# A change to a kernel

A Trainium2 kernel in raw Bass. Each change is traced through the code before it is run; then its result is given, and at the end why.

## The inputs

From the reference program:

~~~python
kernel_name = 'mk_adaln_ffn_d2_seqx_r8_c5d1bc'
~~~

The reference program's inputs, by name, type and shape:

~~~text
x: float32 [64, 32, 512]
cond_128: float32 [64, 128]
fside_S_0: float32 [32]
L0_cond_W0: float32 [128, 128]
L0_cond_b0: float32 [128]
L0_cond_W1: float32 [128, 128]
L0_cond_b1: float32 [128]
L0_cond_W2: float32 [128, 8]
L0_cond_b2: float32 [8]
L0_cond_weight: float32 [8, 32, 32, 1]
L0_cond_bias_k: float32 [8, 32]
L0_ffn_gate_w: float32 [8, 512]
L0_ffn_base_w: float32 [512, 512]
L0_ffn_base_b: float32 [512]
L0_ffn_lora_A: float32 [8, 16, 512]
L0_ffn_lora_B: float32 [8, 512, 16]
L1_cond_weight: float32 [32, 8, 9]
L1_cond_c_weight: float32 [32, 128]
L1_ffn_router_w: float32 [4, 512]
L1_ffn_A: float32 [4, 16, 512]
L1_ffn_B: float32 [4, 512, 16]
~~~

## The kernel

This version passes the check below. Parts that the changes do not touch are left out, as marked.

~~~python
from contextlib import ExitStack
import concourse.bass as bass
from concourse import mybir
F32 = mybir.dt.float32
F32R = mybir.dt.float32r
ALU = mybir.AluOpType
ACT = mybir.ActivationFunctionType
AX_X = mybir.AxisListType.X
P = 128
G = 4
TG = 4
C = 32
BT = P // C
D = 512
DC = D // P
NB = 64
TT = G * TG
TOK = TG * P
# ... lines 19 to 24 left out
LG = ER0 + E0
WX = LG + D
HX = LG + P
PJ = ER1 + E1
QE, QO = 5, 4
NE, NO = QE * PJ, QO * PJ
TAPS = QE + QO
KB = 32 + K0
SCALE0 = 32.0 / 16.0
# ... lines 34 to 40 stand in the diff
        def sem(name):
            return ctx.enter_context(nc.semaphore(name))
        ident = sb("ident", [P, P])
        ones = sb("ones", [P, P])
        ones_r = sb("ones_r", [P, P], F32R)
# ... lines 46 to 51 left out
        lgw_s = sb("lgw_s", [P, DC, LG])
        x1T = sb("x1T", [P, 2, DC, TOK])
        x1_flat = x1T[:, :, :, :].rearrange("p a c n -> p a (c n)")
        wT_s = x1_flat[:, 0, :].rearrange("p (c o) -> p c o", c=DC)
        az_s = x1_flat[:, 1, 0:4 * NE].rearrange("p (m h e) -> p m h e", m=2, h=2)
        lbT_s = x1_flat[:, 1, 4 * NE:4 * NE + D]
# ... lines 58 to 81 left out
        attT = sb("attT", [K0, NB])
        mixT = sb("mixT", [P, TT, BT, C])
        mixbias = sb("mixbias", [P, TT])
# ... lines 85 to 91 stand in the diff
        xw_l = sb("xw_l", [P, DC, WX], F32R)
        base_h, base_l = xw_h[:, :, LG:WX], xw_l[:, :, LG:WX]
        lb_h = sb("lb_h", [P, D], F32R)
        lb_l = sb("lb_l", [P, D], F32R)
        sw_h = sb("sw_h", [P, 2, NE], F32R)
        sw_l = sb("sw_l", [P, 2, NE], F32R)
        uw_h = sb("uw_h", [P, 2, NE], F32R)
        uw_l = sb("uw_l", [P, 2, NE], F32R)
        vw_h = sb("vw_h", [P, 2, NO], F32R)
        vw_l = sb("vw_l", [P, 2, NO], F32R)
# ... lines 102 to 105 left out
        xT_s = sb("xT_s", [P, 2, DC, TOK])
        xTh = sb("xTh", [P, DC, TOK], F32R)
        xTl = sb("xTl", [P, DC, TOK], F32R)
        xp = sb("xp", [P, TG, WX])
        lgs, p0 = xp[:, :, 0:LG], xp[:, :, LG:WX]
        lw = sb("lw", [P, TG, ER0])
        lwTh = sb("lwTh", [P, TOK], F32R)
        lwTl = sb("lwTl", [P, TOK], F32R)
        x1Th = sb("x1Th", [P, DC, TOK], F32R)
        x1Tl = sb("x1Tl", [P, DC, TOK], F32R)
# ... lines 116 to 118 left out
        xsh = sb("xsh", [P, 2, TOK], F32R)
        xsl = sb("xsl", [P, 2, TOK], F32R)
        zh = sb("zh", [P, TG, TAPS, PJ], F32R)
        zl = sb("zl", [P, TG, TAPS, PJ], F32R)
# ... lines 123 to 129 stand in the diff
            return (x1Th, x1Tl) if i < G - 1 else (xTh, xTl)
        def sum_parts(i):
            return (xsh, xsl) if i < G - 1 else (xw_h[:, 0:2, 0:TOK], xw_l[:, 0:2, 0:TOK])
        xs_last = xT_s[:, 0, 0:2, :]
# ... lines 134 to 143 left out
        gate0 = gate_tiles(0, E0)
        gate1 = gate_tiles(1, E1)
        ps = ctx.enter_context(nc.psum_tensor("ps", [P, 8, 512], F32))
        Y = (0, 1, 0, 1)
        DLT = (0, 1, 2, 3)
        DLT_LAST = (4, 5, 0, 1)
        XLG = (0, 1)
        LGM = (6, 0)
# ... lines 152 to 158 stand in the diff
        ctx_b = ps[:, 6, NB:2 * NB]
        attb_b = ps[:, 7, 0:TT * K0]
        psum_b = ps[:, 1, 0:PJ]
        def ring(t, k):
            return RING[(3 * t + "SUV".index(k)) % len(RING)]
        def cols(t):
            return slice(t * P, (t + 1) * P)
        def lg_cols(t):
            return slice(t % 2 * LG, (t % 2 + 1) * LG)
        consts, const_step, ident_ok, out_act, place_step, place_ok, warm_ok, zero_ok = (
            sem(n) for n in ("consts", "const_step", "ident_ok", "out_act", "place_step", "place_ok", "warm_ok", "zero_ok"))
# ... lines 170 to 175 stand in the diff
            sem(n) for n in ("h1_mm", "h1_ok", "h2_mm", "h2_ok", "att_mm", "att_max", "att_exp", "att_inv", "att_ok"))
        attb_mm, attT_mm, attT_ok, prod_ok, agg_ok, mix_ok, mixb_mm, mixb_ok, obc_ok, obc_hi, obc_lo = (
            sem(n) for n in ("attb_mm", "attT_mm", "attT_ok", "prod_ok", "agg_ok", "mix_ok",
                             "mixb_mm", "mixb_ok", "obc_ok", "obc_hi", "obc_lo"))
# ... lines 180 to 187 stand in the diff
                             "lgw_hi", "lgw_lo"))
        gate0_step, dif0_ok, ex0_ok, lw_ok, lwT_mm, lwT_hi, lwT_lo = (
            sem(n) for n in ("gate0_step", "dif0_ok", "ex0_ok", "lw_ok", "lwT_mm", "lwT_hi", "lwT_lo"))
        y_mm, x1_ok, x1_hi, x1_lo, xs_ok, xs_hi, xs_lo = (
            sem(n) for n in ("y_mm", "x1_ok", "x1_hi", "x1_lo", "xs_ok", "xs_hi", "xs_lo"))
        s_mm, u_mm, v_mm, s_ok, ze_ok, zo_ok, ze_hi, zo_hi, ze_lo, zo_lo, z_last = (
            sem(n) for n in ("s_mm", "u_mm", "v_mm", "s_ok", "ze_ok", "zo_ok", "ze_hi", "zo_hi", "ze_lo", "zo_lo", "z_last"))
        pj_mm, pj_ok, gate1_step, dif1_ok, ex1_ok, mw_ok, mwT_mm, mwT_hi, mwT_lo, d_mm, out_ok = (
            sem(n) for n in ("pj_mm", "pj_ok", "gate1_step", "dif1_ok", "ex1_ok", "mw_ok",
# ... lines 197 to 209 left out
        def sum_part(i, n):
            hi, lo = sum_parts(i)
            if i < G - 1:
                pair = x1T[:, i % 2, :, cols(n)].rearrange("p (h s) n -> p h s n", s=2)
                return pair[:, :, 0, :], pair[:, :, 1, :], xs[:, n % 2, :, :], hi[:, :, cols(n)], lo[:, :, cols(n)]
# ... lines 215 to 217 left out
        def _(sp):
            def load_xT(g, c):
                sp.dma_start(xT_s[:, g % 2, c, :], xT[g, :, c, :]).then_inc(xT_in[g % 2][c], 16)
            sp.dma_start(early_s[:, :], early).then_inc(in_early, 16)
# ... lines 222 to 234 stand in the diff
                if g + 2 < G:
                    for c in range(DC):
                        sp.wait_ge(x1_ok, DC * g + c + 1)
                        load_xT(g + 2, c)
                if g:
                    for c in range(DC):
                        sp.wait_ge(out_ok, DC * (g - 1) + c + 1)
                        sp.dma_start(out[g - 1, :, c, :], outb[:, c, :]).then_inc(out_done[c], 16)
            for c in range(DC):
                if c % 2:
                    sp.wait_ge(out_act, c // 2 + 1)
                else:
                    sp.wait_ge(out_ok, DC * (G - 1) + c // 2 + 1)
                sp.dma_start(out[G - 1, :, c, :], outb[:, c, :]).then_inc(out_done[c], 16)
            for c in range(DC):
                sp.wait_ge(out_done[c], 16 * G)
        @block.gpsimd
        def _(pool):
            nc.gpsimd.memset(warm[:, :], 0.0).then_inc(warm_ok, 1)
            nc.gpsimd.memset(ident[:, :], 0.0).then_inc(const_step, 1)
            nc.gpsimd.memset(ones_r[:, :].bitcast(F32), 1.0).then_inc(consts, 1)
            pool.wait_ge(const_step, 1)
            nc.gpsimd.affine_select(out=ident[:, :], in_=ident[:, :], compare_op=ALU.not_equal, fill=1.0,
                                    base=0, pattern=[[-1, P]], channel_multiplier=1).then_inc(consts, 1)
            nc.gpsimd.memset(ones[:, :], 1.0).then_inc(consts, 1)
            nc.gpsimd.memset(lower[:, :, :], 1.0).then_inc(const_step, 1)
            pool.wait_ge(const_step, 2)
            nc.gpsimd.affine_select(out=lower[:, :, :], in_=lower[:, :, :], compare_op=ALU.is_gt, fill=0.0,
                                    base=0, pattern=[[1, E0], [-1, E0]], channel_multiplier=0).then_inc(consts, 1)
            nc.gpsimd.memset(mixT[:, :, :, :].rearrange("p t j o -> p (t j o)"), 0.0).then_inc(zero_ok, 1)
            nc.gpsimd.memset(row_b[:, :].bitcast(F32), 0.0).then_inc(zero_ok, 1)
# ... lines 266 to 274 left out
            def context(g):
                nc.gpsimd.tensor_tensor(pj_ctx[:, :, :], pj_sum[:, :].unsqueeze(1).to_broadcast([P, TG, PJ]),
                                        ctxbias[:, TG * g:TG * (g + 1)].unsqueeze(2).to_broadcast([P, TG, PJ]),
                                        ALU.mult).then_inc(pj_ctx_ok, 1)
            def x_low(g, c):
                pool.wait_ge(x_hi, DC * g + c + 1)
                hi, lo = x_parts(g)
                nc.gpsimd.tensor_tensor(lo[:, c, :], xT_s[:, g % 2, c, :], hi[:, c, :].bitcast(F32),
                                        ALU.subtract).then_inc(x_lo, 1)
            def z_low(p, t):
                pool.wait_ge(ze_hi, TG * p + t + 1)
                nc.gpsimd.tensor_tensor(zl[:, t, 0:QE, :].rearrange("p k e -> p (k e)"), zf[:, t % 2, 0:NE],
                                        zh[:, t, 0:QE, :].bitcast(F32).rearrange("p k e -> p (k e)"),
                                        ALU.subtract).then_inc(ze_lo, 1)
                pool.wait_ge(zo_hi, TG * p + t + 1)
                nc.gpsimd.tensor_tensor(zl[:, t, QE:TAPS, :].rearrange("p k e -> p (k e)"), zf[:, t % 2, NE:NE + NO],
                                        zh[:, t, QE:TAPS, :].bitcast(F32).rearrange("p k e -> p (k e)"),
                                        ALU.subtract).then_inc(zo_lo, 1)
            def x1_low(i, n):
                pool.wait_ge(x1_hi, TG * i + n + 1)
                full, hi, lo = x1_part(i, n)
                nc.gpsimd.tensor_tensor(lo, full, hi.bitcast(F32), ALU.subtract).then_inc(x1_lo, 1)
# ... lines 297 to 318 stand in the diff
                                    tap_h[:, :, :].bitcast(F32).rearrange("p k c -> p (k c)"),
                                    ALU.subtract).then_inc(tap_lo, 1)
            pool.wait_ge(b1_hi, 1)
            nc.gpsimd.tensor_tensor(b1_l[:, :], b1T_s, b1_h[:, :].bitcast(F32), ALU.subtract).then_inc(b1_lo, 1)
# ... lines 323 to 325 left out
            for i in range(1, G):
                p, n = i - 1, i + 1
                if n < G:
                    for c in range(DC):
                        x_low(n, c)
                    if i == 1:
                        pool.wait_ge(ctx_ok, 1)
                        pool.wait_ge(pjsum_ok, 1)
# ... lines 334 to 349 left out
        def _(act):
            act.dma_start(wrep_s[:, :, :], wrep).then_inc(in_wrep, 16)
            act.wait_ge(warm_ok, 1)
            nc.scalar.activation(warm[:, :], warm[:, :], ACT.Gelu)
            def x_high(g, c):
                act.wait_ge(xT_in[g % 2][c], 16 * (g // 2 + 1))
                if g > 1 and c == 0:
                    act.wait_ge(p0_mm, TG * g)
                nc.scalar.activation(x_parts(g)[0][:, c, :], xT_s[:, g % 2, c, :], ACT.Copy).then_inc(x_hi, 1)
            def xl_out(half):
                act.wait_ge(xl_mm, half + 1)
                nc.scalar.activation(lgs[:, 2 * half:2 * half + 2, :],
                                     ps[:, XLG[half], 0:2 * LG].rearrange("p (t e) -> p t e", e=LG),
                                     ACT.Copy).then_inc(xl_ok, 1)
            def xa_out(g, t):
# ... lines 365 to 368 left out
                nc.scalar.activation(xp[:, t, 0:HX], ps[:, P0[t], 0:HX], ACT.Copy).then_inc(xa_ok, 1)
            def p0_out(g, t):
                act.wait_ge(p0_mm, TG * g + t + 1)
                if g == 0:
                    if t == 0:
                        act.wait_ge(agg_ok, 1)
# ... lines 375 to 382 left out
            def z_high(p, t):
# ... lines 384 to 386 left out
                nc.scalar.activation(zh[:, t, 0:QE, :].rearrange("p k e -> p (k e)"), zf[:, t % 2, 0:NE],
                                     ACT.Copy).then_inc(ze_hi, 1)
                act.wait_ge(zo_ok, TG * p + t + 1)
                nc.scalar.activation(zh[:, t, QE:TAPS, :].rearrange("p k e -> p (k e)"), zf[:, t % 2, NE:NE + NO],
                                     ACT.Copy).then_inc(zo_hi, 1)
            def gate_exp(i, g, dif_ok, ex_ok):
                act.wait_ge(dif_ok, i + 1)
                nc.scalar.activation(g["ex"][:, :, :], g["dif"][:, :, :], ACT.Exp).then_inc(ex_ok, 1)
            def lwT_high(i):
                act.wait_ge(lwT_mm, i + 1)
                nc.scalar.activation(lwTh[:, :], ps[:, LWT, :], ACT.Copy).then_inc(lwT_hi, 1)
            def x1_high(i, n):
# ... lines 399 to 406 left out
                nc.scalar.activation(hi, full, ACT.Copy).then_inc(x1_hi, 1)
            def sums_high(i, n):
                act.wait_ge(xs_ok, TG * i + n + 1)
                even, odd, full, hi, lo = sum_part(i, n)
                nc.scalar.activation(hi, full, ACT.Copy).then_inc(xs_hi, 1)
            def mwT_high(p):
                act.wait_ge(mwT_mm, p + 1)
                for a in range(2):
                    nc.scalar.activation(mw_half(mwT, 0, a), mw_half(ps, a, a), ACT.Copy).then_inc(mwT_hi, 1)
            def bias_high(g):
                act.wait_ge(obc_ok, g + 1)
                if g:
                    act.wait_ge(brow_mm, g)
                nc.scalar.activation(row_b[0:K0, :], xs_flat[0:K0, :], ACT.Copy).then_inc(obc_hi, 1)
            def mix_place(g):
                act.wait_ge(agg_ok, MIX_STEPS[g])
                for j in range(BT):
                    rows = slice(j * C, (j + 1) * C)
                    nc.scalar.activation(mixT[rows, TG * g:TG * (g + 1), j, :], agg[rows, TG * g:TG * (g + 1), :],
                                         ACT.Copy).then_inc(mix_ok, 1)
            def base_high(c):
                act.wait_ge(in_base[c], 16)
                nc.scalar.activation(base_h[:, c, :], wT_s[:, c, :], ACT.Copy).then_inc(base_hi, 1)
            act.wait_ge(in_early, 16)
            act.wait_ge(h1_mm, 1)
            nc.scalar.activation(h1T[:, :], ps[:, HID, 0:NB], ACT.Gelu,
                                 bias=early_s[:, A_B0:A_B0 + 1]).then_inc(h1_ok, 1)
            act.wait_ge(h2_mm, 1)
            nc.scalar.activation(h2T[:, :], ps[:, HID, 0:NB], ACT.Gelu,
                                 bias=early_s[:, A_B1:A_B1 + 1]).then_inc(h2_ok, 1)
            act.wait_ge(att_max, 1)
# ... lines 438 to 474 stand in the diff
            act.wait_ge(in_tap, 16)
# ... lines 476 to 481 stand in the diff
                xa_out(1, t)
            bias_high(1)
            act.wait_ge(pjsum_mm, 1)
            nc.scalar.activation(pj_sum[:, :], psum_b, ACT.Copy).then_inc(pjsum_ok, 1)
            for t in range(TG):
                x1_high(0, t)
# ... lines 488 to 498 stand in the diff
                    x_high(n, c)
                for t in range(TG):
                    s_out(p, t)
                    z_high(p, t)
                    x1_high(i, t)
                sums_high(i, 0)
                sums_high(i, 1)
                xa_out(n, 0)
                sums_high(i, 2)
                xa_out(n, 1)
                sums_high(i, 3)
# ... lines 510 to 521 left out
            nc.scalar.activation(ident_r[:, :], ident[:, :], ACT.Copy).then_inc(ident_ok, 1)
# ... lines 523 to 547 left out
            for n, c in enumerate((1, 3)):
                act.wait_ge(d_mm, DC * p + c + 1)
                act.wait_ge(out_done[c], 16 * p)
                nc.scalar.activation(outb[:, c, :], ps[:, DLT_LAST[c], :], ACT.Copy).then_inc(out_act, 1)
        @block.vector
        def _(dve):
            GATE_STEPS = 7
            def gates(i, g, logits, e, scale, step_sem, dif_ok, ex_ok):
# ... lines 556 to 566 left out
                nc.vector.tensor_tensor(g["dif"][:, :, :], logits,
                                        g["top"][:, :].unsqueeze(2).to_broadcast([P, TG, e]),
                                        ALU.subtract).then_inc(dif_ok, 1)
# ... lines 570 to 583 left out
            def mix_sum(step, prod, t0, n):
# ... lines 585 to 588 left out
                nc.vector.reduce_sum(agg[:, t0:t0 + n, :], prod, AX_X).then_inc(agg_ok, 1)
            def mix_half(g, half):
                step = MIX_STEPS[g - 1] + half + 1
                dve.wait_ge(agg_ok, step - 1)
                mix_sum(step, prod_half, TG * g + half * TG // 2, TG // 2)
            def logits(i, t):
                dve.wait_ge(lg_mm, TG * i + 2 * (t // 2) + 2)
                if i == 0:
                    dve.wait_ge(lgsum_ok, 1)
                    dve.wait_ge(mixb_ok, 1)
                nc.vector.scalar_tensor_tensor(out=lgs[:, t, :], in0=lg_sum[:, :], scalar=mixbias[:, TG * i + t:TG * i + t + 1],
                                               in1=ps[:, LGM[t // 2], lg_cols(t)], op0=ALU.mult, op1=ALU.add).then_inc(lg_ok, 1)
            def route0(i):
# ... lines 602 to 605 left out
                nc.vector.tensor_tensor(lw[:, :, :].rearrange("p t (e r) -> p t e r", r=R),
                                        lgs[:, :, 0:ER0].rearrange("p t (e r) -> p t e r", r=R),
                                        gate0["w"][:, :, :].unsqueeze(3).to_broadcast([P, TG, E0, R]),
# ... lines 609 to 615 left out
            def bias_x(i, c):
                dve.wait_ge(brow_mm, i + 1)
                dve.wait_ge(xT_in[i % 2][c], 16 * (i // 2 + 1))
# ... lines 619 to 625 stand in the diff
                dve.wait_ge(y_mm, DC * i + c + 1)
                dve.wait_ge(xb_ok, DC * i + c + 1)
                nc.vector.scalar_tensor_tensor(out=x1T[:, i % 2, c, :], in0=ps[:, Y[c], :],
                                               scalar=side_s[:, S_BB + c:S_BB + c + 1], in1=xT_s[:, i % 2, c, :],
                                               op0=ALU.add, op1=ALU.add).then_inc(x1_ok, 1)
            def z_full(p, t):
# ... lines 632 to 639 left out
                nc.vector.tensor_tensor(zf[:, t % 2, 0:NE], ps[:, ring(t, "U"), 0:NE], s_sb[:, t % 2, :],
                                        ALU.add).then_inc(ze_ok, 1)
                dve.wait_ge(v_mm, TG * p + t + 1)
                nc.vector.tensor_tensor(zf[:, t % 2, NE:NE + NO], ps[:, ring(t, "V"), 0:NO], s_sb[:, t % 2, 0:NO],
                                        ALU.add).then_inc(zo_ok, 1)
            def route1(p):
                dve.wait_ge(pj_mm, p + 1)
                dve.wait_ge(pj_ctx_ok, p + 1)
                nc.vector.tensor_tensor(pj[:, :, :], ps[:, PJB, 0:TG * PJ].rearrange("p (t e) -> p t e", e=PJ),
                                        pj_ctx[:, :, :], ALU.add).then_inc(pj_ok, 1)
# ... lines 650 to 661 left out
            def make_out(p, c):
# ... lines 663 to 665 left out
                nc.vector.tensor_tensor(outb[:, c, :], ps[:, DLT[c], :], x1T[:, p % 2, c, :], ALU.add).then_inc(out_ok, 1)
            def sums(i, n):
# ... lines 668 to 676 left out
                nc.vector.tensor_tensor(full, even, odd, ALU.add).then_inc(xs_ok, 1)
# ... lines 678 to 681 left out
            def x_low(c):
                dve.wait_ge(x_hi, c + 1)
                hi, lo = x_parts(0)
                minus(lo[:, c, :], xT_s[:, 0, c, :], hi[:, c, :]).then_inc(x_lo, 1)
            def base_low(c):
                dve.wait_ge(base_hi, c + 1)
                minus(base_l[:, c, :], wT_s[:, c, :], base_h[:, c, :]).then_inc(base_lo, 1)
# ... lines 689 to 695 left out
            nc.vector.reduce_max(att_m[:, :], ps[0:NB, ATT, 0:K0], AX_X, negate=True).then_inc(att_max, 1)
            dve.wait_ge(att_exp, 1)
            nc.vector.reciprocal(att_r[:, :], att_s[:, :]).then_inc(att_inv, 1)
            dve.wait_ge(att_inv, 1)
            nc.vector.tensor_scalar(att_n[:, :], att_e[:, :], att_r[:, 0:1], None, ALU.mult).then_inc(att_ok, 1)
# ... lines 701 to 715 stand in the diff
                rows = slice(j * C, (j + 1) * C)
                last = nc.vector.tensor_copy(mixbias[rows, :], mixb_b[rows, j:NB:BT])
            last.then_inc(mixb_ok, 1)
            dve.wait_ge(in_side, 16)
            for j in range(BT):
                rows = slice(j * C, (j + 1) * C)
# ... lines 722 to 727 stand in the diff
                logits(0, t)
            dve.wait_ge(consts, 4)
            route0(0)
            bias_low(0)
            dve.wait_ge(lb_hi, 1)
# ... lines 733 to 746 stand in the diff
            dve.wait_ge(agg_ok, MIX_STEPS[G - 1])
            bias_low(1)
            for t in range(TG):
                logits(1, t)
# ... lines 751 to 768 stand in the diff
                    for c in range(DC):
                        make_x1(i, c)
# ... lines 771 to 836 left out
        def _(pe):
            def keep_busy(bank, n):
                for _ in range(n):
                    nc.tensor.matmul(ps[:, bank, 0:2 * P], ones_r[:, :], ones_r[:, :].unsqueeze(1).to_broadcast([P, 2, P]),
                                     start=True, stop=True)
            def hi_lo(dst, stationary, moving, start=True, stop=True):
                n = len(stationary)
                for c in range(n):
                    (sh, sl), (mh, ml) = stationary[c], moving[c]
                    nc.tensor.matmul(dst, sh, mh, start=start and c == 0, stop=False)
                    nc.tensor.matmul(dst, sh, ml, start=False, stop=False)
                    last = nc.tensor.matmul(dst, sl, mh, start=False, stop=stop and c == n - 1)
# ... lines 849 to 863 stand in the diff
                else:
                    pe.wait_ge(xa_ok, TG * (i - 1) + t + 1)
                    if t == 0 and i == 1:
                        pe.wait_ge(xb_ok, DC)
# ... lines 868 to 872 left out
                nc.tensor.matmul(ps[:, LGM[t // 2], lg_cols(t)], mixer(i, t), lgs[:, t, :],
                                 start=True, stop=True).then_inc(lg_mm, 1)
            def x_first(g, t, chunks=range(DC)):
# ... lines 876 to 888 left out
                for c in chunks:
                    pe.wait_ge(x_lo, DC * g + c + 1)
                    last = hi_lo(ps[:, P0[t], 0:HX], [(hi[:, c, cols(t)], lo[:, c, cols(t)])],
                                 [(xw_h[:, c, 0:HX], xw_l[:, c, 0:HX])], start=c == 0, stop=c == DC - 1)
                if chunks[-1] == DC - 1:
                    last.then_inc(xa_mm, 1)
            def x_base(g, t, chunks=range(DC)):
                first = HX if g else LG
                hi, lo = x_parts(g)
                for c in chunks:
                    if g == 0:
                        pe.wait_ge(x_lo, c + 1)
                        pe.wait_ge(base_lo, c + 1)
                    elif c == 0:
                        pe.wait_ge(xa_ok, TG * (g - 1) + t + 1)
                    last = hi_lo(ps[:, P0[t], 0:WX - first], [(hi[:, c, cols(t)], lo[:, c, cols(t)])],
                                 [(xw_h[:, c, first:WX], xw_l[:, c, first:WX])], start=c == 0, stop=c == DC - 1)
                if chunks[-1] == DC - 1:
                    last.then_inc(p0_mm, 1)
            def turn_lw(i):
                pe.wait_ge(lw_ok, i + 1)
                for t in range(TG):
                    last = nc.tensor.transpose(ps[:, LWT, cols(t)], lw[:, t, :], ident[:, :])
                last.then_inc(lwT_mm, 1)
            def mix_base(i, c):
                if c >= 2:
                    pe.wait_ge(x1_ok, DC * i + c - 1)
# ... lines 916 to 922 stand in the diff
                    pe.wait_ge(out_ok, DC * (i - 2) + c + 1)
                if i == 1 and c == 1:
                    pe.wait_ge(pjsum_ok, 1)
                for t in range(TG):
                    pe.wait_ge(p0_ok, TG * i + t + 1)
                    nc.tensor.matmul(ps[:, Y[c], cols(t)], p0[:, t, cols(c)], mixer(i, t), start=t == 0, stop=False)
            def bias_row(i):
                pe.wait_ge(obc_lo, i + 1)
                if i == 0:
                    pe.wait_ge(lwT_lo, 1)
                elif i == 1:
                    pe.wait_ge(prod_ok, MIX_STEPS[G - 1])
                else:
                    pe.wait_ge(mwT_lo, 2 * (i - 1))
                nc.tensor.matmul(ps[:, BROW[i], :], ones_r[0:KB, :], row_b[:, :], start=True, stop=True).then_inc(brow_mm, 1)
            def experts0(i, c):
                if c == 0:
                    pe.wait_ge(lwT_lo, i + 1)
                    if i == 0:
                        pe.wait_ge(lb_lo, 1)
# ... lines 943 to 950 left out
            def project(p, t):
# ... lines 952 to 958 left out
                if p == 0 and t == 0:
                    pe.wait_ge(suv_lo, 3)
# ... lines 961 to 966 left out
                hi_lo(ps[:, ring(t, "S"), 0:NE], [(sum_h[:, h, cols(t)], sum_l[:, h, cols(t)]) for h in range(2)],
                      [(sw_h[:, h, :], sw_l[:, h, :]) for h in range(2)]).then_inc(s_mm, 1)
# ... lines 969 to 978 left out
                hi_lo(ps[:, ring(t, "V"), 0:NO],
                      [(x1_h[:, 2 * h + 1, cols(t)], x1_l[:, 2 * h + 1, cols(t)]) for h in range(2)],
                      [(vw_h[:, h, :], vw_l[:, h, :]) for h in range(2)]).then_inc(v_mm, 1)
            def taps(p):
                if p < G - 1:
                    pe.wait_ge(xb_ok, DC * (p + 2))
                else:
                    pe.wait_ge(mwT_lo, 2 * p)
                for ready, odd, ks in ((ze_lo, False, range(QE)), (zo_lo, True, range(QE, TAPS))):
# ... lines 988 to 992 left out
                    last = hi_lo(ps[:, PJB, 0:TG * PJ], [(tap_h[:, k, :], tap_l[:, k, :]) for k in ks],
                                 [(zh[:, :, k, :], zl[:, :, k, :]) for k in ks], start=not odd, stop=odd)
                last.then_inc(pj_mm, 1)
            def turn_mw(p):
                pe.wait_ge(mw_ok, p + 1)
                for q in range(TG // 2):
                    last = nc.tensor.transpose(ps[:, MWT, q * P:(q + 1) * P],
                                               mw[:, 2 * q:2 * q + 2, :].rearrange("p a e -> p (a e)"), ident[:, :])
                last.then_inc(mwT_mm, 1)
            def experts1(p, c):
# ... lines 1003 to 1020 left out
                nc.tensor.matmul(ps[:, bank, :], b1_l[:, cols(c)], mwT[:, :], start=False, stop=True).then_inc(d_mm, 1)
            def place_x1(c):
# ... lines 1023 to 1029 left out
                for part in x1_parts(G - 1):
                    nc.tensor.matmul(ps[:, DLT_LAST[c], :], ident_r[:, :], part[:, c, :],
                                     start=part is x1_parts(G - 1)[0], stop=False)
            pe.wait_ge(consts, 1)
            keep_busy(4, 12)
# ... lines 1035 to 1089 stand in the diff
                    x_first(1, t, (c,))
# ... lines 1091 to 1109 stand in the diff
                for t in range(TG):
                    project(p, t)
                x_first(n, 0)
# ... lines 1113 to 1116 left out
                x_base(n, 0)
# ... lines 1118 to 1150 left out
def kernel(**inputs):
# ... lines 1152 to 1156 left out
    def by_chunk(m):
        return m.reshape(*m.shape[:-1], 2, P, 2).swapaxes(-1, -2)
    def rows_by_chunk(m):
        return by_chunk(m.T).reshape(-1, DC, P).transpose(2, 1, 0)
    xT = by_chunk(a["x"].reshape(G, TOK, D)).transpose(0, 4, 2, 3, 1).reshape(G, P, DC, TOK)
    early = _np.zeros((P, A_N), _np.float32)
    early[:, A_COND:A_COND + NB] = a["cond_128"].T
    early[:, A_W0:A_W0 + P] = a["L0_cond_W0"]
    early[:, A_W1:A_W1 + P] = a["L0_cond_W1"]
    early[:, A_W2:A_W2 + K0] = a["L0_cond_W2"]
    early[:, A_B0] = a["L0_cond_b0"]
    early[:, A_B1] = a["L0_cond_b1"]
    early[0, A_B2:A_B2 + K0] = a["L0_cond_b2"]
    early[0:K0, A_MB:A_MB + P] = _np.tile(a["L0_cond_bias_k"], (1, BT))
    side = _np.zeros((P, S_N), _np.float32)
    side[:, S_CTX:S_CTX + P] = _np.tile(a["L1_cond_c_weight"].T, (1, BT))
    side[:, S_FS] = _np.tile(a["fside_S_0"], BT)
    side[:, S_BB:S_BB + DC] = by_chunk(a["L0_ffn_base_b"]).reshape(DC, P).T
# ... lines 1175 to 1180 stand in the diff
    rows = _np.concatenate([a["L1_ffn_A"].reshape(ER1, D), a["L1_ffn_router_w"]], 0).T
    padded = _np.zeros((D + 16, PJ), _np.float32)
    padded[4:4 + D] = rows
    az = _np.zeros((P, 2, 2, QE, PJ), _np.float32)
    for m in range(2):
        for h in range(2):
            for q in range(QE):
                first = 2 * (P * h + q) + m
                az[:, m, h, q] = padded[first:first + 2 * P:2]
    tapw = _np.zeros((BT, C, TAPS, BT, C), _np.float32)
    conv = a["L1_cond_weight"]
    CI = conv.shape[1]
    for n in range(TAPS):
        k = 2 * n if n < QE else 2 * (n - QE) + 1
        for g in range(C // CI):
            own = slice(g * CI, (g + 1) * CI)
            for j in range(BT):
# ... lines 1198 to 1204 stand in the diff
        args.append(nc.dram_tensor(f"in_{name}_dram", v.shape, _mybir.dt.from_np(v.dtype), kind="ExternalInput").ap())
    args.append(nc.dram_tensor("out_0_dram", (G, P, DC, TOK), F32, kind="ExternalOutput").ap())
    two_layer_mixer(nc, *args)
    r = _run(nc, [arrays], core_ids=[0])
    o = _np.asarray(r.results[0]["out_0_dram"]).reshape(G, P, 2, 2, TOK)
    return o.transpose(0, 4, 2, 1, 3).reshape(NB, C, D)
~~~

## The check

Each version is built for the chip and then run in the instruction-level simulator with its race detector on. The run must end, and the outputs must be finite and agree with the reference within bounds. A version can fail by a data race, a semaphore race, a deadlock, NaN or inf, wrong values, a read of memory that it has not written, or a refusal by the build. The simulator fills memory that was never written with NaN and refuses most reads of bytes that still belong to an earlier tile. The race detector takes semaphore waits and drains, with what follows from them, as order. Queue order serves between TensorE's matmuls and transposes, except in the row-tile case below; on another engine it does not order a compute instruction's write after an earlier compute instruction's read, whatever the distance. It also counts as data races, when nothing orders them, two engines on one PSUM bank and 32-partition quadrant, reads included; two matmuls from different row tiles of one tiling mode into one bank and quadrant; and two Pool instructions in which different Q7 cores both read or both write the same 16 partitions, the cores being counted from each operand's start partition. A wait on an engine's compute instruction covers its earlier compute instructions. Most reads of SBUF or PSUM bytes last written under another tensor's name are refused, padding included.

## Change 1, to the kernel above

~~~diff
--- before.py
+++ after.py
@@ -34,7 +34,7 @@
 SCALE1 = 16.0 / 16.0 ** 0.5
 A_COND, A_W0, A_W1, A_W2, A_B0, A_B1, A_B2, A_MB, A_N = 0, 64, 192, 320, 328, 329, 330, 338, 466
 S_CTX, S_FS, S_BB, S_N = 0, 128, 129, 133
-def two_layer_mixer(nc: bass.Bass, xT, early, wrep, lgw, wT, lbT, az, tapw, b1T, side, out):
+def two_layer_mixer(nc: bass.Bass, xT, early, wrep, lgw, wT, wrow, lbT, az, tapw, b1T, side, out):
     with ExitStack() as ctx:
         def sb(name, shape, dt=F32):
             return ctx.enter_context(nc.sbuf_tensor(name, shape, dt))
@@ -85,7 +85,6 @@
         ctxbias = sb("ctxbias", [P, TT])
         lg_sum = sb("lg_sum", [P, LG])
         pj_sum = sb("pj_sum", [P, PJ])
-        row_w = sb("row_w", [1, D])
         sum_w = sb("sum_w", [P, DC])
         row_b = sb("row_b", [KB, TOK], F32R)
         xw_h = sb("xw_h", [P, DC, WX], F32R)
@@ -123,7 +122,10 @@
         mwT = sb("mwT", [P, TOK], F32R)
         prods = [p0[:, :, 0:C * K0].rearrange("p t (o k) -> p t o k", o=C),
                  x1_flat[:, 0, 0:TG * C * K0].rearrange("p (t o k) -> p t o k", t=TG, o=C)]
-        ud = x1_flat[:, 0, 2 * TOK:2 * TOK + 2 * NO].rearrange("p (h e) -> p h e", h=2)
+        ud = sb("ud", [P, 2, NO])
+        wrow_s = p0
+        lgw_t = xp[:, 0:3, 0:LG]
+        az_t = sb("az_t", [P, 3, PJ])
         def x_parts(g):
             return (xTh, xTl) if g else (x1Th, x1Tl)
         def x1_parts(i):
@@ -152,7 +154,7 @@
         P0 = (2, 3, 4, 5)
         LWT, PJB, MWT = 6, 7, 7
         RING = (2, 3, 4, 5)
-        HID, ATT, LGS, BSUM, WSUM = 7, 6, 5, 1, 1
+        HID, ATT, LGS = 7, 6, 1
         BROW = (6, 7, 7, 7)
         attT_b = ps[0:K0, 6, 0:NB]
         mixb_b = ps[:, 6, 0:NB]
@@ -170,6 +172,7 @@
         in_early, in_wrep, in_lgw, in_side, in_lb, in_az, in_tap, in_b1 = (
             sem(f"in_{n}") for n in ("early", "wrep", "lgw", "side", "lb", "az", "tap", "b1"))
         in_base = [sem(f"in_base{c}") for c in range(DC)]
+        in_wrow = [sem(f"in_wrow{c}") for c in range(DC)]
         xT_in = [[sem(f"xT_in{a}{c}") for c in range(DC)] for a in range(2)]
         out_done = [sem(f"out_done{c}") for c in range(DC)]
         h1_mm, h1_ok, h2_mm, h2_ok, att_mm, att_max, att_exp, att_inv, att_ok = (
@@ -180,8 +183,8 @@
         base_hi, base_lo, lb_hi, lb_lo, dif_ok, suv_hi, suv_lo, tap_hi, tap_lo, b1_hi, b1_lo = (
             sem(n) for n in ("base_hi", "base_lo", "lb_hi", "lb_lo", "dif_ok", "suv_hi", "suv_lo",
                              "tap_hi", "tap_lo", "b1_hi", "b1_lo"))
-        lgsum_mm, lgsum_ok, bsum_mm, bsum_ok, wsum_mm, wsum_ok, brow_mm, xb_ok, ctx_mm, ctx_ok, pjsum_mm, pjsum_ok, pj_ctx_ok = (
-            sem(n) for n in ("lgsum_mm", "lgsum_ok", "bsum_mm", "bsum_ok", "wsum_mm", "wsum_ok", "brow_mm", "xb_ok", "ctx_mm", "ctx_ok",
+        lgt_ok, lgsum_mm, lgsum_ok, azt_ok, wsum_ok, brow_mm, xb_ok, ctx_mm, ctx_ok, pjsum_mm, pjsum_ok, pj_ctx_ok = (
+            sem(n) for n in ("lgt_ok", "lgsum_mm", "lgsum_ok", "azt_ok", "wsum_ok", "brow_mm", "xb_ok", "ctx_mm", "ctx_ok",
                              "pjsum_mm", "pjsum_ok", "pj_ctx_ok"))
         x_hi, x_lo, xl_mm, xl_ok, xa_mm, xa_ok, p0_mm, p0_ok, lg_mm, lg_ok, lgw_hi, lgw_lo = (
             sem(n) for n in ("x_hi", "x_lo", "xl_mm", "xl_ok", "xa_mm", "xa_ok", "p0_mm", "p0_ok", "lg_mm", "lg_ok",
@@ -222,13 +225,15 @@
             sp.dma_start(lgw_s[:, :, :], lgw).then_inc(in_lgw, 16)
             for c in range(DC):
                 load_xT(0, c)
+                sp.dma_start(wT_s[:, c, :], wT[:, c, :]).then_inc(in_base[c], 16)
             sp.dma_start(side_s[:, :], side).then_inc(in_side, 16)
-            for c in range(DC):
-                sp.dma_start(wT_s[:, c, :], wT[:, c, :]).then_inc(in_base[c], 16)
             sp.dma_start(az_s, az).then_inc(in_az, 16)
             sp.dma_start(lbT_s, lbT).then_inc(in_lb, 16)
             for c in range(DC):
                 load_xT(1, c)
+            sp.wait_ge(agg_ok, 1)
+            for c in range(DC):
+                sp.dma_start(wrow_s[:, c, :], wrow[:, c, :]).then_inc(in_wrow[c], 16)
             sp.dma_start(tapw_s, tapw).then_inc(in_tap, 16)
             sp.dma_start(b1T_s, b1T).then_inc(in_b1, 16)
             for g in range(G):
@@ -297,22 +302,31 @@
             def shifted_low(n, lo, full, hi):
                 pool.wait_ge(suv_hi, n)
                 nc.gpsimd.tensor_tensor(lo, full, hi.bitcast(F32), ALU.subtract).then_inc(suv_lo, 1)
+            pool.wait_ge(in_lgw, 16)
+            nc.gpsimd.tensor_tensor(lgw_t[:, 0:2, :], lgw_s[:, 0:2, :], lgw_s[:, 2:4, :], ALU.add).then_inc(const_step, 1)
+            pool.wait_ge(const_step, 3)
+            nc.gpsimd.tensor_tensor(lgw_t[:, 2, :], lgw_t[:, 0, :], lgw_t[:, 1, :], ALU.add).then_inc(lgt_ok, 1)
             pool.wait_ge(in_early, 16)
             pool.wait_ge(attT_ok, 1)
             bias_rows(0)
             pool.wait_ge(in_az, 16)
             nc.gpsimd.tensor_tensor(ue[:, :, :], az_s[:, 0, :, :], az_s[:, 1, :, :], ALU.subtract).then_inc(dif_ok, 1)
+            nc.gpsimd.tensor_tensor(az_t[:, 0:2, :], az_s[:, 0, :, 2 * PJ:3 * PJ], az_s[:, 1, :, 2 * PJ:3 * PJ],
+                                    ALU.add).then_inc(const_step, 1)
+            pool.wait_ge(const_step, 4)
+            nc.gpsimd.tensor_tensor(az_t[:, 2, :], az_t[:, 0, :], az_t[:, 1, :], ALU.add).then_inc(azt_ok, 1)
             pool.wait_ge(base_lo, DC)
-            pool.wait_ge(base_hi, DC)
-            nc.gpsimd.tensor_tensor(ud, az_s[:, 0, :, PJ:NE], az_s[:, 1, :, 0:NO], ALU.subtract).then_inc(dif_ok, 1)
+            x_low(1, 0)
+            x_low(1, 1)
+            pool.wait_ge(lb_lo, 1)
+            x_low(1, 2)
+            x_low(1, 3)
+            nc.gpsimd.tensor_tensor(ud[:, :, :], az_s[:, 0, :, PJ:NE], az_s[:, 1, :, 0:NO], ALU.subtract).then_inc(dif_ok, 1)
             shifted_low(1, sw_l[:, :, :], az_s[:, 1, :, :], sw_h[:, :, :])
-            pool.wait_ge(lb_lo, 1)
-            for c in range(DC):
-                x_low(1, c)
             pool.wait_ge(dif_ok, 1)
             shifted_low(2, uw_l[:, :, :], ue[:, :, :], uw_h[:, :, :])
             pool.wait_ge(dif_ok, 2)
-            shifted_low(3, vw_l[:, :, :], ud, vw_h[:, :, :])
+            shifted_low(3, vw_l[:, :, :], ud[:, :, :], vw_h[:, :, :])
             bias_rows(1)
             pool.wait_ge(tap_hi, 1)
             nc.gpsimd.tensor_tensor(tap_l[:, :, :].rearrange("p k c -> p (k c)"), tapw_s,
@@ -438,37 +452,37 @@
             nc.scalar.activation(att_e[:, :], ps[0:NB, ATT, 0:K0], ACT.Exp, bias=att_m[:, :],
                                  accum_out=att_s[:, :]).then_inc(att_exp, 1)
             x_high(0, 0)
-            x_high(0, 1)
+            base_high(0)
             act.wait_ge(attT_mm, 1)
             nc.scalar.activation(attT[:, :], attT_b, ACT.Copy).then_inc(attT_ok, 1)
-            x_high(0, 2)
-            x_high(0, 3)
-            base_high(0)
+            for c in range(1, DC):
+                x_high(0, c)
+                base_high(c)
+            act.wait_ge(zero_ok, 1)
+            mix_place(0)
+            xl_out(0)
+            xl_out(1)
+            nc.scalar.activation(xw_h[:, :, 0:LG], lgw_s[:, :, :], ACT.Copy).then_inc(lgw_hi, 1)
+            act.wait_ge(in_az, 16)
+            nc.scalar.activation(sw_h[:, :, :], az_s[:, 1, :, :], ACT.Copy).then_inc(suv_hi, 1)
+            x_high(1, 0)
+            x_high(1, 1)
             act.wait_ge(lgsum_mm, 1)
             nc.scalar.activation(lg_sum[:, :], ps[:, LGS, 0:LG], ACT.Copy).then_inc(lgsum_ok, 1)
-            base_high(1)
-            xl_out(0)
-            base_high(2)
-            base_high(3)
-            xl_out(1)
-            nc.scalar.activation(xw_h[:, :, 0:LG], lgw_s[:, :, :], ACT.Copy).then_inc(lgw_hi, 1)
-            act.wait_ge(zero_ok, 1)
-            mix_place(0)
-            act.wait_ge(in_az, 16)
-            nc.scalar.activation(sw_h[:, :, :], az_s[:, 1, :, :], ACT.Copy).then_inc(suv_hi, 1)
             act.wait_ge(zero_ok, 2)
             bias_high(0)
+            gate_exp(0, gate0, dif0_ok, ex0_ok)
+            act.wait_ge(in_lb, 16)
+            nc.scalar.activation(lb_h[:, :], lbT_s, ACT.Copy).then_inc(lb_hi, 1)
+            x_high(1, 2)
+            x_high(1, 3)
             act.wait_ge(dif_ok, 1)
             nc.scalar.activation(uw_h[:, :, :], ue[:, :, :], ACT.Copy).then_inc(suv_hi, 1)
-            act.wait_ge(in_lb, 16)
-            nc.scalar.activation(lb_h[:, :], lbT_s, ACT.Copy).then_inc(lb_hi, 1)
-            act.wait_ge(dif_ok, 2)
-            nc.scalar.activation(vw_h[:, :, :], ud, ACT.Copy).then_inc(suv_hi, 1)
-            gate_exp(0, gate0, dif0_ok, ex0_ok)
-            act.wait_ge(bsum_mm, 1)
-            nc.scalar.activation(row_w[:, :], ps[0:1, BSUM, :], ACT.Copy).then_inc(bsum_ok, 1)
             for c in range(DC):
-                x_high(1, c)
+                act.wait_ge(in_wrow[c], 16)
+                nc.scalar.activation(wrow_s[:, c, :], wrow_s[:, c, :], ACT.Copy,
+                                     accum_out=sum_w[:, c:c + 1]).then_inc(wsum_ok, 1)
+            act.wait_ge(wsum_ok, DC)
             for t in range(TG):
                 p0_out(0, t)
             lwT_high(0)
@@ -476,6 +490,8 @@
             nc.scalar.activation(tap_h[:, :, :].rearrange("p k c -> p (k c)"), tapw_s, ACT.Copy).then_inc(tap_hi, 1)
             act.wait_ge(in_b1, 16)
             nc.scalar.activation(b1_h[:, :], b1T_s, ACT.Copy).then_inc(b1_hi, 1)
+            act.wait_ge(dif_ok, 2)
+            nc.scalar.activation(vw_h[:, :, :], ud[:, :, :], ACT.Copy).then_inc(suv_hi, 1)
             for g in range(1, G):
                 mix_place(g)
             for t in range(TG):
@@ -488,11 +504,13 @@
             gate_exp(1, gate0, dif0_ok, ex0_ok)
             p0_out(1, 0)
             p0_out(1, 1)
+            sums_high(0, 0)
+            sums_high(0, 1)
             p0_out(1, 2)
             lwT_high(1)
             p0_out(1, 3)
-            for t in range(TG):
-                sums_high(0, t)
+            sums_high(0, 2)
+            sums_high(0, 3)
             for i in range(1, G - 1):
                 p, n = i - 1, i + 1
                 for c in range(DC):
@@ -619,7 +637,7 @@
                 dve.wait_ge(x_lo, DC * i + c + 1)
                 if i == 0:
                     dve.wait_ge(xl_mm, 2)
-                    dve.wait_ge(wsum_ok, 1)
+                    dve.wait_ge(wsum_ok, DC)
                 nc.vector.scalar_tensor_tensor(out=xT_s[:, i % 2, c, :], in0=ps[:, BROW[i], :], scalar=sum_w[:, c:c + 1],
                                                in1=xT_s[:, i % 2, c, :], op0=ALU.mult, op1=ALU.add).then_inc(xb_ok, 1)
             def make_x1(i, c):
@@ -701,15 +719,13 @@
             nc.vector.scalar_tensor_tensor(out=att_d[:, :, :], in0=att_e[:, :].unsqueeze(1).to_broadcast([NB, TT, K0]),
                                            scalar=att_r[:, 0:1], in1=tile_of[:, :].unsqueeze(2).to_broadcast([NB, TT, K0]),
                                            op0=ALU.mult, op1=ALU.mult).then_inc(att_ok, 1)
-            for c in range(DC):
-                x_low(c)
+            x_low(0)
             base_low(0)
+            x_low(1)
+            base_low(1)
             dve.wait_ge(attb_mm, 1)
             dve.wait_ge(in_wrep, 16)
             mix_sum(1, prods[0], 0, TG)
-            base_low(1)
-            base_low(2)
-            base_low(3)
             dve.wait_ge(mixb_mm, 1)
             dve.wait_ge(ctx_mm, 1)
             for j in range(BT):
@@ -722,6 +738,10 @@
                 last = nc.vector.tensor_scalar(ctxbias[rows, :], ctx_b[rows, j:NB:BT],
                                                side_s[rows, S_FS:S_FS + 1], None, ALU.add)
             last.then_inc(ctx_ok, 1)
+            x_low(2)
+            base_low(2)
+            x_low(3)
+            base_low(3)
             dve.wait_ge(lgw_hi, 1)
             minus(xw_l[:, :, 0:LG], lgw_s[:, :, :], xw_h[:, :, 0:LG]).then_inc(lgw_lo, 1)
             for t in range(TG):
@@ -733,14 +753,11 @@
             minus(lb_l[:, :], lbT_s, lb_h[:, :]).then_inc(lb_lo, 1)
             dve.wait_ge(base_lo, DC)
             mix_sum(2, prods[1], TG, TG)
-            dve.wait_ge(wsum_mm, 1)
-            nc.vector.tensor_copy(sum_w[:, :], ps[:, WSUM, 0:DC]).then_inc(wsum_ok, 1)
             mix_half(2, 0)
             lwT_low(0)
             mix_half(2, 1)
             mix_half(3, 0)
             mix_half(3, 1)
-            dve.wait_ge(suv_lo, 3)
             for c in range(DC):
                 bias_x(0, c)
                 make_x1(0, c)
@@ -751,18 +768,21 @@
             route0(1)
             sums(0, 0)
             sums(0, 1)
+            bias_x(1, 0)
             lwT_low(1)
-            bias_x(1, 0)
             sums_low(0, 0)
             sums(0, 2)
+            bias_x(1, 1)
             sums_low(0, 1)
             sums(0, 3)
             make_x1(1, 0)
             sums_low(0, 2)
             sums_low(0, 3)
-            for c in range(1, DC):
-                bias_x(1, c)
-                make_x1(1, c)
+            make_x1(1, 1)
+            bias_x(1, 2)
+            make_x1(1, 2)
+            bias_x(1, 3)
+            make_x1(1, 3)
             for i in range(1, G - 1):
                 p, n = i - 1, i + 1
                 if i > 1:
@@ -849,15 +869,14 @@
                 return last
             def mixer(i, t):
                 return mixT[:, TG * i + t, :, :].rearrange("p j o -> p (j o)")
-            def x_logits(half, tiles=(0, 1)):
+            def x_logits(c):
                 pe.wait_ge(in_lgw, 16)
-                for t in (2 * half + a for a in tiles):
-                    for c in range(DC):
-                        pe.wait_ge(xT_in[0][c], 16)
-                        last = nc.tensor.matmul(ps[:, XLG[half], lg_cols(t)], xT_s[:, 0, c, cols(t)], lgw_s[:, c, :],
-                                                start=c == 0, stop=c == DC - 1)
-                if tiles[-1]:
-                    last.then_inc(xl_mm, 1)
+                pe.wait_ge(xT_in[0][c], 16)
+                for t in range(TG):
+                    last = nc.tensor.matmul(ps[:, XLG[t // 2], lg_cols(t)], xT_s[:, 0, c, cols(t)], lgw_s[:, c, :],
+                                            start=c + t % 2 == 0, stop=c == DC - 1 and t % 2 == 1)
+                    if c == DC - 1 and t % 2:
+                        last.then_inc(xl_mm, 1)
             def mix_logits(i, t):
                 if i == 0:
                     pe.wait_ge(xl_ok, t // 2 + 1)
@@ -916,7 +935,7 @@
                 elif i < 2:
                     pe.wait_ge(lg_ok, TG * (i + 1))
                     if i == 0:
-                        pe.wait_ge(wsum_ok, 1)
+                        pe.wait_ge(lgsum_ok, 1)
                     else:
                         pe.wait_ge(x1_ok, DC * i)
                 else:
@@ -1035,55 +1054,43 @@
             pe.wait_ge(in_early, 16)
             nc.tensor.matmul(ps[:, HID, 0:NB], early_s[:, A_W0:A_W0 + P], early_s[:, A_COND:A_COND + NB],
                              start=True, stop=True).then_inc(h1_mm, 1)
-            keep_busy(4, 4)
+            keep_busy(4, 2)
             pe.wait_ge(h1_ok, 1)
             nc.tensor.matmul(ps[:, HID, 0:NB], early_s[:, A_W1:A_W1 + P], h1T[:, :], start=True, stop=True).then_inc(h2_mm, 1)
             pe.wait_ge(consts, 3)
             nc.tensor.matmul(ps[0:NB, ATT, 0:K0], ones[0:1, 0:NB], early_s[0:1, A_B2:A_B2 + K0], start=True, stop=False)
-            keep_busy(4, 4)
+            keep_busy(4, 2)
             pe.wait_ge(h2_ok, 1)
             nc.tensor.matmul(ps[0:NB, ATT, 0:K0], h2T[:, :], early_s[:, A_W2:A_W2 + K0], start=False, stop=True).then_inc(att_mm, 1)
-            pe.wait_ge(in_lgw, 16)
-            for c in range(DC):
-                last = nc.tensor.matmul(ps[:, LGS, 0:LG], ones[:, :], lgw_s[:, c, :], start=c == 0, stop=c == DC - 1)
-            last.then_inc(lgsum_mm, 1)
-            keep_busy(4, 2)
-            x_logits(0, (0,))
+            x_logits(0)
             pe.wait_ge(att_ok, 1)
             nc.tensor.transpose(attT_b, att_n[:, :], ident[0:NB, 0:NB]).then_inc(attT_mm, 1)
             pe.wait_ge(place_ok, 1)
             pe.wait_ge(att_ok, 2)
             nc.tensor.matmul(attb_b, place_r[:, :, :].rearrange("b j c -> b (j c)"),
                              att_d[:, :, :].rearrange("b t k -> b (t k)"), start=True, stop=True).then_inc(attb_mm, 1)
-            x_logits(0, (1,))
             x_logits(1)
+            for t in range(TG):
+                x_base(0, t, (0,))
             pe.wait_ge(attT_ok, 1)
             nc.tensor.matmul(mixb_b, early_s[0:K0, A_MB:A_MB + P], attT[:, :], start=True, stop=True).then_inc(mixb_mm, 1)
             pe.wait_ge(in_side, 16)
             nc.tensor.matmul(ctx_b, side_s[:, S_CTX:S_CTX + P], early_s[:, A_COND:A_COND + NB],
                              start=True, stop=True).then_inc(ctx_mm, 1)
-            pe.wait_ge(lgsum_ok, 1)
-            for t in range(TG):
-                x_base(0, t, (0,))
+            x_logits(2)
+            x_logits(3)
             for t in range(TG):
                 x_base(0, t, (1,))
+            pe.wait_ge(xl_ok, 2)
+            pe.wait_ge(lgt_ok, 1)
+            nc.tensor.matmul(ps[:, LGS, 0:LG], ones[:, :], lgw_t[:, 2, :], start=True, stop=True).then_inc(lgsum_mm, 1)
             pe.wait_ge(mixb_ok, 1)
             pe.wait_ge(ctx_ok, 1)
             for t in range(TG):
                 mix_logits(0, t)
-            pe.wait_ge(base_lo, DC)
-            for n, part in enumerate((base_h, base_l)):
-                for c in range(DC):
-                    last = nc.tensor.matmul(ps[:, BSUM, :], ones_r[:, :], part[:, c, :],
-                                            start=n + c == 0, stop=n == 1 and c == DC - 1)
-            last.then_inc(bsum_mm, 1)
             for c in range(2, DC):
                 for t in range(TG):
                     x_base(0, t, (c,))
-            pe.wait_ge(bsum_ok, 1)
-            for c in range(DC):
-                last = nc.tensor.matmul(ps[:, WSUM, c:c + 1], row_w[0:1, cols(c)], ones[0:1, 0:1], start=True, stop=True)
-            last.then_inc(wsum_mm, 1)
             turn_lw(0)
             for c in range(DC):
                 for t in range(TG):
@@ -1091,19 +1098,15 @@
             make_y(0)
             for t in range(TG):
                 mix_logits(1, t)
-            pe.wait_ge(in_az, 16)
+            pe.wait_ge(azt_ok, 1)
             pe.wait_ge(x1_ok, DC)
-            for m in range(2):
-                for h in range(2):
-                    last = nc.tensor.matmul(psum_b, ones[:, :], az_s[:, m, h, 2 * PJ:3 * PJ],
-                                            start=m + h == 0, stop=m + h == 2)
-            last.then_inc(pjsum_mm, 1)
+            nc.tensor.matmul(psum_b, ones[:, :], az_t[:, 2, :], start=True, stop=True).then_inc(pjsum_mm, 1)
             x_base(1, 0)
             x_base(1, 1)
+            bias_row(1)
             x_base(1, 2)
             turn_lw(1)
             x_base(1, 3)
-            bias_row(1)
             for i in range(1, G - 1):
                 p, n = i - 1, i + 1
                 make_y(i)
@@ -1175,6 +1178,7 @@
     wrep = _np.tile(a["L0_cond_weight"][..., 0].transpose(2, 1, 0), (BT, 1, 1))
     lgw = rows_by_chunk(_np.concatenate([a["L0_ffn_lora_A"].reshape(ER0, D), a["L0_ffn_gate_w"]], 0).T)
     wT = rows_by_chunk(by_chunk(a["L0_ffn_base_w"].T).reshape(D, D))
+    wrow = by_chunk(a["L0_ffn_base_w"].T).reshape(D, DC, P).transpose(2, 1, 0)
     lbT = by_chunk(a["L0_ffn_lora_B"].transpose(0, 2, 1)).reshape(ER0, D)
     b1T = by_chunk(a["L1_ffn_B"].transpose(0, 2, 1)).reshape(ER1, D)
     b1T = _np.concatenate([b1T, b1T], 0)
@@ -1198,7 +1202,7 @@
                 tapw[j, own, n, j, own] = conv[own, :, TAPS - 1 - k].T
     arrays, args = {}, []
     nc = _bacc.Bacc("TRN2", target_bir_lowering=False, num_devices=1)
-    for name, v in (("xT", xT), ("early", early), ("wrep", wrep), ("lgw", lgw), ("wT", wT), ("lbT", lbT),
+    for name, v in (("xT", xT), ("early", early), ("wrep", wrep), ("lgw", lgw), ("wT", wT), ("wrow", wrow), ("lbT", lbT),
                     ("az", az.reshape(P, 2, 2, NE)), ("tapw", tapw.reshape(P, TAPS * P)), ("b1T", b1T), ("side", side)):
         v = _np.ascontiguousarray(v)
         arrays[f"in_{name}_dram"] = v
~~~

### Trace

1. The hunks in order.
   - Signature: adds `wrow`. `row_w` is dropped.
   - `ud` moves to its own SBUF tensor. `wrow_s = p0`, `lgw_t = xp[:, 0:3, 0:LG]` and `az_t` [P, 3, PJ] are new.
   - Banks: `LGS` goes from 5 to 1; `BSUM` and `WSUM` go.
   - Semaphores: `in_wrow[c]`, `lgt_ok` and `azt_ok` come; the bsum and wsum_mm ones go.
   - SP: `wT` chunks are interleaved with `xT`; the `wrow` loads come after `agg_ok` 1.
   - Pool: `lgw_t` sums, `az_t` sums, and `x_low(1, c)` moved ahead of `ud`.
   - ACT: start reordered, `sum_w` through `accum_out`, `vw_h` later, `sums_high(0, ..)` interleaved.
   - DVE: `wsum_ok` DC, x_low/base_low reordered, the `suv_lo` 3 wait dropped, layer order for i = 1 changed.
   - PE: `x_logits` per chunk, `mix_base` waits `lgsum_ok`, `lgsum` is one matmul, `pjsum` is one matmul, `bias_row(1)` earlier.
   - Host: `wrow` is built and passed.

2. `ud` and `vw_h`. Pool writes `ud[:, :, :]`, then increments `dif_ok` to 2. ACT waits `dif_ok` 2 before `vw_h`. `shifted_low(3, ...)` waits `dif_ok` 2 and `suv_hi` 3. The increments of `suv_hi` are sw, uw, vw, in that order on ACT. The old address inside `x1_flat[:, 0]` is no longer used, so `make_x1(0, c)` cannot overwrite `ud`.

3. Does dropping `dve.wait_ge(suv_lo, 3)` expose `az_s`, which lies in `x1T[:, 1]`? The first DVE write there is `make_x1(1, 0)`. `bias_low(1)` comes before it; its body is left out, but `bias_high(1)` on ACT waits `obc_ok` 2, from `bias_rows(1)` on Pool after all `shifted_low` calls. `bias_x(1, 0)` waits `brow_mm` 2, and `bias_row(1)` on PE waits `obc_lo` 2, which subtracts the high part. So the Pool reads and ACT's `sw_h` come before the write.

4. PSUM in `x_logits`. For c = 0: t = 0 has start True in bank 0, t = 1 start False in bank 0, t = 2 start True in bank 1, t = 3 start False. The Trainium skill's PSUM page says `first_mm` clears the written bits of the whole bank over the written quadrants, so tile 1's first matmul overwrites its own columns. For c = 1 and 2 everything accumulates. For c = 3, t = 1 gives `xl_mm` 1 and t = 3 gives 2. No second start clears bank 0 or 1 midway.

5. Bank 1 for `LGS`. PE waits `xl_ok` 2, so ACT has finished reading banks 0 and 1 before `nc.tensor.matmul(ps[:, LGS, 0:LG], ...)`. ACT reads it after `lgsum_mm` 1, and `mix_base(0, 1)` waits `lgsum_ok`. The bank sequence holds.

6. The operand of that matmul is `lgw_t[:, 2, :]`, which is `xp[:, 2, 0:LG]`. The kernel also has `lgs, p0 = xp[:, :, 0:LG], xp[:, :, LG:WX]`. So `lgw_t` is exactly `lgs[:, 0:3, :]`. Who else writes it? Among others, `xl_out(0)` writes `lgs[:, 0:2, :]` and `xl_out(1)` writes `lgs[:, 2:4, :]`, both on ACT.

7. Is there an order between Pool and ACT here? Pool: `pool.wait_ge(in_lgw, 16)`, then tiles 0 and 1 of `lgw_t` (`const_step` 3), then tile 2 (`lgt_ok` 1), the latter also reading tiles 0 and 1. ACT before `xl_out(0)`:
   - `warm_ok`, `in_early`, `h1_mm`, `h2_mm`, `att_max`, `xT_in`, `in_base`, `attT_mm`;
   - `zero_ok` 1, incremented by Pool before these adds;
   - `agg_ok` 1 through `mix_place(0)`;
   - `xl_mm` 1 and 2.

   None is incremented by Pool at or after the `lgw_t` adds.

8. Could PE or DVE carry the order indirectly? `xl_mm` comes from `x_logits(3)`; PE before it waits `consts`, `in_early`, `h1_ok`, `h2_ok`, `place_ok`, `att_ok`, `attT_ok`, `in_side`, `in_lgw`, `xT_in`, `x_lo` 1 and `base_lo` 1. For group 0 both lows come from DVE, not Pool. `lgt_ok` is waited only after `xl_ok` 2. `agg_ok` 1 follows DVE's `attb_mm` and `in_wrep`; Pool's next signal, `obc_ok`, is first met in `bias_high(0)`, after both `xl_out` calls. The body of `mix_sum` is partly left out, but it is unchanged code and `lgt_ok` is new, so it cannot wait on that; `const_step` 3 is likewise a new value.

9. Result of steps 7 and 8: Pool's writes of `xp[:, 0:2, 0:LG]` and ACT's `xl_out(0)` write are unordered, and so are Pool's tile 2 write and `xl_out(1)`. Pool's read of tiles 0 and 1 against `xl_out(0)` is unordered too. The order is missing on every schedule.

10. What would the values be? PE reads `lgw_t[:, 2, :]` only after both `xl_ok` 2 and `lgt_ok`. If Pool was first, as is likely in time, tile 2 now holds token logits and `lg_sum` is a sum of those. If Pool was last, `logits(0, 2)` uses weight sums in place of x logits. Either way values are wrong, but this shows only at the comparison at the end.

11. `wrow_s = p0`, each chunk P columns of D. SP waits `agg_ok` 1, by which `prods[0]` has been reduced. ACT reads chunk c after `in_wrow[c]` 16, writes it in place, and `act.wait_ge(wsum_ok, DC)` precedes `p0_out(0, t)`. `lgs` columns are not touched by the DMA. This access is ordered. Shapes: `wrow_s[:, c, :]` is [P, D] and `wrow[:, c, :]` is [P, 512].

12. `az_t` has its own tensor: Pool waits `const_step` 4 before the second add, and PE waits `azt_ok`. The cumulative `const_step` counts are 1, 2, 3, 4 in Pool order; the left-out lines use `place_step` by name, so this holds as far as shown.

13. Deadlock check. ACT's `lgsum_mm` wait needs PE past `xl_ok` 2 and `lgt_ok`; both `xl_out` calls precede it on ACT and Pool's add waits only DMA. Pool's `lb_lo` wait needs DVE `route0(0)`, hence ACT's `gate_exp(0)` and `lb_h`, which need no later Pool result. `x_low(1, 3)` needs `x_hi` 8, issued before ACT's `dif_ok` 2 wait. No cycle is found.

14. Weighing: the overlap of `lgw_t` with `lgs` is an unordered write pair between Pool and ACT, independent of timing, and it comes near the start. The wrong `lg_sum` follows from the same overlap but would be judged only later. The race detector is therefore expected to report a data race first.

Verdict before the run: it fails with a data race (chance of passing: 4 in 100).

### Result

The version failed with a data race.

~~~text
RaceCondition: Single-core race (core 0)
WRITE(xp) without proper synchronization with prior op READ(xp) which is Pool instruction #16, but this WRITE is only synchronized with Pool instructions through #13.
Prior Instruction I-146 :  PL TensorTensor wait:S[const_step]>=3 out=[dt.float32@xp_set+1296:[[2592, 128], [1, 136]]] in=[dt.float32@xp_set:[[2592, 128], [1, 136]], dt.float32@xp_set+648:[[2592, 128], [1, 136]]] op=AluOpType.add  update:S[lgt_ok]++1
Current Instruction I-340 : ACT Activation wait:S[xl_mm]>=1 out=[dt.float32@xp_set:[[2592, 128], [648, 2], [1, 136]]] in=[dt.float32@ps_set:[[4096, 128], [1, 272]], 0, 1, 0] func=ActivationFunctionType.Copy  update:S[xl_ok]++1
~~~

## Trying a fix

Step 9 found it: Pool's `lgt_ok` add I-146 reads `xp`, and ACT's `xl_out(0)`, I-340, overwrites it knowing Pool only through #13, not #16. The sums need bytes outside `lgs`. `ud` is free until Pool's later `lb_lo` wait, and reusing it adds no SBUF.

~~~diff
--- before.py
+++ after.py
@@ -125,5 +125,5 @@
         ud = sb("ud", [P, 2, NO])
         wrow_s = p0
-        lgw_t = xp[:, 0:3, 0:LG]
+        lgw_t = ud[:, :, :].rearrange("p h e -> p (h e)")[:, 0:3 * LG].rearrange("p (c e) -> p c e", c=3)
         az_t = sb("az_t", [P, 3, PJ])
         def x_parts(g):
~~~

Nothing writes `ud` before Pool's subtraction. That follows `lb_lo`, which DVE raises after `logits(0, t)` waited `lgsum_ok`, hence after PE's read and, through `lgt_ok`, Pool's own reads. Three times 136 is 408 floats; `ud` holds 8 times `PJ`, likely over 512. The remaining risk is a second fault in the many reordered lines, some resting on left-out bodies; the traced waits make a pass more likely. Chance of passing: 81 in 100.

The patched version passed the check.

The run confirms the patched version in the simulator; it was not run on a chip. The patch cures the fault and keeps the sum of the four `lgw_s` chunks on Pool. It gives up no overlap the code shows, since the `ud` subtraction already followed `lb_lo`. A tensor of its own would also do if SBUF has room. "Nothing writes `ud` before Pool's subtraction" is false: Pool's two `lgw_t` adds now write it.

## Why change 1 failed

The deciding rule is in the message: a compute instruction's write must be synchronized with another engine's prior compute read of the same bytes. Before the change the `lgs` columns of `xp` held no Pool scratch in the printed lines, and PE summed `lgw_s` directly.

A chip could give wrong values: the Trainium skill's architecture page calls engines independent and unsynced access to the same memory a real hazard. The values of either order were not run.

The trace in hindsight. The forecast was right. Steps 6 to 9 decided it: the alias, then the missing order between Pool's adds and `xl_out`. The message confirms the Pool read in step 9 against `xl_out(0)`; the write pairs follow from the code.

Step 10, "`logits(0, 2)` uses weight sums in place of x logits", is false: `mix_logits(0, 2)` on PE reads `lgs[:, 2, :]`, while `logits(0, 2)` writes it. Step 11, "each chunk P columns of D", is false: each chunk is [P, D], 512 columns per partition. Step 13, "Pool's add waits only DMA", is false for the add that raises `lgt_ok`: it also waits for `const_step` 3, which Pool's own first add raises.

Steps 3 and 8 rest on the left-out bodies of `bias_rows` for who increments `obc_ok`. Step 8 leans on left-out lines of `mix_sum`; the message's #13 settles that. The pass of the patched version also settles the deadlock doubt in step 13 for the simulator. The wrong values of step 10 go with the alias.

To carry over. When a change puts a scratch view on part of an existing buffer, expand every other view of that buffer. Check that each access to the shared bytes, on any engine, is ordered either before the scratch's first write or after its last use, by a wait or an explicit drain, directly or by a chain through other engines; between TensorE's matmuls and transposes queue order serves, except in the row-tile case.
